# A change to a kernel

A Trainium2 kernel in raw Bass. Each change is traced through the code before it is run; then its result is given, and at the end why.

## The inputs

From the reference program:

~~~python
kernel_name = 'mk_seq_postln_d1_jaxref_r8_0fd8a5'
~~~

The reference program's inputs, by name, type and shape:

~~~text
L0_attn_x: float32 [32, 256, 128]
L0_attn_Ws: float32 [16, 128]
L0_attn_bs: float32 [16]
L0_attn_Wi: float32 [16, 128]
L0_attn_bi: float32 [16]
L0_attn_Wo: float32 [128, 16]
L0_attn_bo: float32 [128]
L0_attn_Wg: float32 [128, 128]
L0_attn_bg: float32 [128]
L0_attn_ln_w: float32 [128]
L0_attn_ln_b: float32 [128]
L0_attn_A: float32 [16, 16]
L0_ffn_gate_w: float32 [8, 128]
L0_ffn_gate_b: float32 [8]
L0_ffn_w1: float32 [8, 128, 176]
L0_ffn_b1: float32 [8, 176]
L0_ffn_w3: float32 [8, 128, 176]
L0_ffn_b3: float32 [8, 176]
L0_ffn_w2: float32 [8, 176, 128]
L0_ffn_b2: float32 [8, 128]
L0_ffn_sw1: float32 [128, 176]
L0_ffn_sb1: float32 [176]
L0_ffn_sw3: float32 [128, 176]
L0_ffn_sb3: float32 [176]
L0_ffn_sw2: float32 [176, 128]
L0_ffn_sb2: float32 [128]
~~~

## The kernel

This version passes the check below. Parts that the changes do not touch are left out, as marked.

~~~python
import concourse.bass as bass
from concourse import mybir
from contextlib import ExitStack
from functools import partial
def rnn_gate_moe_block(nc, x, Ws, bs, Wi, bi, Wo, bo, Wg, bg, ln_w, ln_b, A,
                       gate_w, gate_b, w1, b1, w3, b3, w2, b2, sw1, sb1, sw3, sb3, sw2, sb2, out):
    fp32, bf16, int32 = mybir.dt.float32, mybir.dt.bfloat16, mybir.dt.int32
    ALU, ACT, AX = mybir.AluOpType, mybir.ActivationFunctionType, mybir.AxisListType
    B, S, D = x.shape
    N = A.shape[0]
    E, _, H = w1.shape
    P = 128
    STEPS = 16
    TOK = B * STEPS
    Q = TOK // P
    TILES = S // STEPS
    REST = H - P
    EPS = 1e-5
    FILLER, TAKEN = -2e30, -1e30
    ROUNDER = float(3 * 2 ** 22)
    EARLY = 10
    PAGE, HALF = 2 * P, 2
    PAGES = [-((E * (PAGE - 1) - 2 * TOK * EARLY) // PAGE)]
    PAGES.append((2 * TOK * TILES + E * (PAGE - 1)) // PAGE - PAGES[0])
    PHASES = (EARLY - 1, TILES - 1)
    EARLY_PAGES = (2 * TOK * EARLY + E * (PAGE - 1)) // PAGE
    STRIDE = TOK * TILES + PAGE
    ROW = D + 2
    DEST, GAIN = D, D + 1
    SLOTS_OUT = 2 * TOK * TILES
    W1A, W3A, WB, W2A, W2B, WIDE = 0, P, 2 * P, 3 * P, 4 * P, 5 * P
    BIAS = WB + REST
    REST3 = 64
    ONE, LARGE = 64, 64.0
    AT = dict(load=-56, in_stats=-44, in_rstd=-42, in_scale=-34, in_norm=-23, xnT=-18, xnT_out=-16, gate=-14, gate_out=-12, u=-4,
              ho=16, og=19, ogT=21, x1=23, mid_stats=25, mid_root0=26, mid_root1=27, mid_root2=28,
              mid_norm0=31, mid_norm1=33, second=34, x1T=36, x1T_out=38, logits=42, logits_out=43, shared=39)
    AT_OWN = {
        0: dict(AT, xnT=-19, xnT_out=-17, u=-10, gate=0, gate_out=2),
        1: dict(AT, in_norm=-17, xnT=-12, xnT_out=-11, u=-9, gate=-7, gate_out=-6),
        14: dict(AT, x1=23, mid_stats=24, mid_root0=25, mid_root1=25, mid_root2=26, mid_norm0=27, mid_norm1=28,
                 second=29, x1T=29, x1T_out=30, logits=33, logits_out=33),
        15: dict(AT, og=18, ogT=19, x1=20, mid_stats=20, mid_root0=21, mid_root1=21, mid_root2=22, mid_norm0=23,
                 mid_norm1=24, second=24, x1T=25, x1T_out=26, logits=28, logits_out=28)}
    GROUPS = [(0, 1), (2, 3), (4, 5), (6, 7), (8, 9), (10, 11), (12, 13), (14, 15)]
    ROUTE = dict(top=46, tanh=48, exp=49, score=51, best=53, take=55, choose=57, rank=61, place=63, weigh=66, count=65, table=67, sums=72, passed=75, pages=78, rest=80, scatter=66)
    ROUTE_LATE = {
# ... lines 48 to 51 left out
    RATE = {9: 0.5, 11: 2, 13: 2, 15: 2}
    PAD_AT, PAGES_FROM = 276, 250
    LOOK = 4
    NX, NW, NH, NY, NT, NE, NL, NG, NS, NP, NB = 10, 7, 3, 5, 5, 8, 5, 3, 3, 3, 4
    APART, FILL, AFTER, BETWEEN = 0, 0, 6, 3
    STAGES = ("T", "xT", "w3a", "w1a", "wb", "t3a", "za", "t3b", "zb", "silu", "down", "down_too", "out", "send")
    SPARSE = dict(zip(STAGES, (0, 0, 1, 2, 4, 2, 4, 8, 9, 12, 15, 16, 20, 21)))
    HOLE = dict(zip(STAGES, (0, 0, 1, 1, 2, 2, 3, 3, 4, 5, 7, 7, 9, 10)))
    DENSE = dict(zip(STAGES, (0, 0, 1, 1, 1, 1, 1, 1, 1, 1, 3, 3, 3, 4)))
    def at(what, k):
        return STEPS * k + AT_OWN.get(k, AT)[what]
    def routed(what, b):
        k = GROUPS[b][-1]
        return STEPS * k + ROUTE_LATE.get(k, ROUTE)[what]
    def event(what, n, after=0):
        found = [k for k in range(TILES) if at(what, k) == n - after]
        return found[0] if found else None
    def group(what, n):
        found = [b for b in range(len(GROUPS)) if routed(what, b) == n]
        return found[0] if found else None
    def group_of(k):
        return next(b for b, tiles in enumerate(GROUPS) if k in tiles)
    def closes(b):
        return GROUPS[b][-1] in PHASES
    def phase_of(b):
        return PHASES.index(GROUPS[b][-1])
# ... lines 78 to 95 left out
    UNITS = lay_out_units()
    UNIT_AT = {unit[0]: u for u, unit in enumerate(UNITS)}
    SHARED_UNIT = {unit[2:4]: u for u, unit in enumerate(UNITS) if unit[1] == "shared"}
    UNIT_OF_PAGE = {unit[2]: u for u, unit in enumerate(UNITS) if unit[1] == "page"}
    BASE_PAGE = [0, PAGES[0]]
    LATE = min(k for k in range(TILES) if at("x1T", k) >= STEPS * TILES)
    LATE_GROUP = min(b for b in range(len(GROUPS)) if routed("rank", b) > at("x1", LATE))
    HELD = [(at("x1T", k), at("x1T_out", k) + 1) for k in range(LATE)]
    HELD += [(routed("rank", b), routed("place", b)) for b in range(LATE_GROUP)]
    HELD += [(routed("count", b), routed("table", b)) for b in range(LATE_GROUP) if closes(b)]
    def lay_out_stages():
        slots, pages = [], []
        for n, kind, *rest in UNITS:
            pace = SPARSE if n < STEPS * (TILES - 1) else HOLE if n < PAGES_FROM else DENSE
            slot = {what: n + pace[what] for what in STAGES}
            if kind == "page":
# ... lines 112 to 145 left out
    SLOT = lay_out_stages()
    def stage(what, n):
        return [u for u, slot in enumerate(SLOT) if slot[what] == n]
    def units_at(n, *whats):
        return [u for u, slot in enumerate(SLOT) if any(slot[what] == n for what in whats)]
    def pages_at(what, n):
        return [(u, UNITS[u][2]) for u in stage(what, n) if UNITS[u][1] == "page"]
    def page_start(j):
        return UNITS[UNIT_OF_PAGE[j]][0]
    LOAD_AT = []
# ... lines 156 to 162 left out
    SOON, GAP = 6, 4
    STORED = [SLOT[UNIT_OF_PAGE[j - 1]]["send"] for j in (EARLY_PAGES, sum(PAGES))]
    SUM_AT = {k: STORED[0] + 4 + GAP * k if k < SOON else STORED[1] + 4 + 3 * (k - SOON) for k in range(TILES)}
    SUM_SOON = dict(load=-2, add=0, add_too=1, stats=2, stats_too=3, rstd=5, scale=6, norm0=7, norm1=8, store=10)
    SUM_LAST = dict(load=-5, add=0, fold=1, add_too=2, stats=3, stats_too=3, rstd=4, scale=6, norm0=7, norm1=8, store=9)
    def summed(n, what):
        found = [k for k in range(TILES) if n == SUM_AT[k] + (SUM_SOON if k < SOON else SUM_LAST).get(what, END)]
        return found[0] if found else None
    BEGIN, END = -48, max(SUM_AT.values()) + 14
    def scatters(n):
        found = []
        for b, tiles in enumerate(GROUPS):
            first = routed("scatter", b)
            rate = RATE.get(tiles[-1], 0.5)
            if n >= first:
                found += [(b, i) for i in range(2 * Q * len(tiles)) if n == first + int(i / rate)]
        return found
    xv = x.rearrange("b (k tq q) d -> k b tq (q d)", tq=STEPS // Q, q=Q)
    ov = out.rearrange("b (k tq q) d -> k b tq (q d)", tq=STEPS // Q, q=Q)
    with ExitStack() as ctx:
        def sb(name, shape, dt=fp32):
            return ctx.enter_context(nc.sbuf_tensor(name, shape, dt))
        def pb(name, shape=(P, TOK)):
            return ctx.enter_context(nc.psum_tensor(name, list(shape), fp32))
        def sem(name):
            return ctx.enter_context(nc.semaphore(name))
        xs = nc.dram_tensor("xs", (E * STRIDE + PAGE, ROW), fp32).ap()
        ys = nc.dram_tensor("ys", (SLOTS_OUT + PAGE, D), fp32).ap()
        packed = nc.dram_tensor("packed", (E, P, WIDE), fp32).ap()
# ... lines 192 to 212 left out
        gb = sb("gb", [P, E])
        bgc, lnw, lnb = (vcol[:, i:i + 1] for i in range(3))
        bsc, bic = vcol[0:N, 3:4], vcol[0:N, 4:5]
        weights = sb("weights", [P, E + 1, WIDE])
        xt = [sb(f"xt{i}", [P, Q, D]) for i in range(NT)]
        xn = sb("xn", [P, Q, D])
        xnT = [sb(f"xnT{i}", [D, TOK]) for i in range(2)]
        gth = [sb(f"gth{i}", [D, TOK]) for i in range(NG)]
        hT = [sb(f"hT{i}", [P, TOK]) for i in range(2)]
        og = sb("og", [D, TOK])
        x1r = [sb(f"x1r{i}", [P, Q, D]) for i in range(2)]
        x1 = sb("x1", [P, NE * 2 * Q, ROW])
        x1T = [[sb(f"x1T{h}_{i}", [D, PAGE]) for i in range(n)] for h, n in enumerate((NS, TILES))]
        yb = [sb(f"yb{k}", [P, Q, D]) for k in range(TILES)]
        NORMS = {"in": 2, "mid": 2, "out": 3}
# ... lines 228 to 232 left out
        J = 2 * Q
# ... lines 234 to 265 left out
        FOLD = 3
        ysum = [sb(f"ysum{i}", [P, Q - FOLD, D]) for i in range(2)]
        yo, yn = xt[0:4], [xt[4], xn, x1r[0]]
        pu = [pb(f"pu{i}") for i in range(2)]
        pm = pb("pm")
        pt, p1, p3, ph, py = pb("pt"), pb("p1"), pb("p3"), pb("ph"), pb("py")
        po = [pu[0], pu[1], pm, pt]
        def transposer(k):
            return pt if k < LATE else pu[k % 2]
        def ranker(b):
            return pt if b < LATE_GROUP else pu[LATE % 2]
        vectors_loaded, biases_loaded, rows_zeroed = sem("vectors_loaded"), sem("biases_loaded"), sem("rows_zeroed")
        state_weights_loaded, out_weights_loaded = sem("state_weights_loaded"), sem("out_weights_loaded")
        weights_zeroed, weights_loaded, gate_b_loaded = sem("weights_zeroed"), sem("weights_loaded"), sem("gate_b_loaded")
        biases_ready, packed_stored = sem("biases_ready"), sem("packed_stored")
        id_made, const_made, pool_step, consts_ready = sem("id_made"), sem("const_made"), sem("pool_step"), sem("consts_ready")
        setup_dve, setup_tr = sem("setup_dve"), sem("setup_tr")
        state_weights_ready, out_weights_ready = sem("state_weights_ready"), sem("out_weights_ready")
        x_loaded = [sem(f"x_loaded{i}") for i in range(NT)]
        bn_done = {w: sem(f"bn_done_{w}") for w in ("in", "mid", "out")}
        ve_ready = {w: sem(f"ve_ready_{w}") for w in ("in", "mid", "out")}
        mv_ready = {w: sem(f"mv_ready_{w}") for w in ("in", "mid", "out")}
        pool_r, root_step = {w: sem(f"pool_r_{w}") for w in ("in", "out")}, sem("root_step")
        shift_ready = {w: sem(f"shift_ready_{w}") for w in ("in", "mid", "out")}
        normed = {w: sem(f"normed_{w}") for w in ("in", "mid", "out")}
        xnT_ps, xnT_ready, gate_ps, gate_ready = sem("xnT_ps"), sem("xnT_ready"), sem("gate_ps"), sem("gate_ready")
        h_ps, h_ready, ho_ps, og_ready, ogT_ps = sem("h_ps"), sem("h_ready"), sem("ho_ps"), sem("og_ready"), sem("ogT_ps")
        v_ready, second_copied = sem("v_ready"), [sem(f"second_copied{i}") for i in range(NE)]
        half_kept = [sem(f"half_kept{i}") for i in range(NE)]
        x1T_ps, x1T_ready = sem("x1T_ps"), sem("x1T_ready")
        lg_ps, lg_ready, route_step, th_ready = sem("lg_ps"), sem("lg_ready"), sem("route_step"), sem("th_ready")
        held_ready, rank_ps, place_ready, gain_ready = sem("held_ready"), sem("rank_ps"), sem("place_ready"), sem("gain_ready")
        count_ps, table_step, table_ready = sem("count_ps"), sem("table_step"), sem("table_ready")
        ends_ready = sem("ends_ready")
        dest_made, pad_made, pad_stored = sem("dest_made"), sem("pad_made"), sem("pad_stored")
        xs_scattered = [sem(f"xs_scattered{b}") for b in range(len(GROUPS))]
        xp_loaded, wp_loaded = [sem(f"xp_loaded{i}") for i in range(NX)], [sem(f"wp_loaded{i}") for i in range(NW)]
        xpT_ps, xpT_ready, w3_ps = sem("xpT_ps"), sem("xpT_ready"), sem("w3_ps")
        t3a_ready, t3b_ready = sem("t3a_ready"), sem("t3b_ready")
        za_ready, zb_ready, hid_ready, down_ps = sem("za_ready"), sem("zb_ready"), sem("hid_ready"), sem("down_ps")
        w1_ps, wb_ps = sem("w1_ps"), sem("wb_ps")
        evacuated, y_scattered = sem("evacuated"), [sem(f"y_scattered{i}") for i in range(NY)]
        yl_loaded, ysum_ready, yo_ready = [sem(f"yl_loaded{i}") for i in range(NL)], sem("ysum_ready"), sem("yo_ready")
        po_ps = sem("po_ps")
        out_stored = [sem(f"out_stored{i}") for i in range(3)]
        consts_set = sem("consts_set")
        block = ctx.enter_context(nc.Block())
        def wait(eng, s, v):
            if v > 0:
                eng.wait_ge(s, v)
        def step_cols(t):
            tq, q = divmod(t, Q)
            return slice(q * P + tq, (q + 1) * P, STEPS // Q)
        def x1_rows(k, c):
            first = (k % NE) * 2 * Q + c * Q
            return x1[:, first:first + Q, 0:D]
        def summed_rows(i, q):
            return po[i % 4][:, q * D:(q + 1) * D] if q < FOLD and i >= SOON else yo[i % 4][:, q, :]
        def of_sum(k):
            return slice(FOLD if k >= SOON else 0, Q)
        def kept_of(k):
            return len(range(k, APART - 1, -NE))
        def x1T_half(k, h):
            return x1T[h][k if h else k % NS][:, :]
        def scattered(b):
            return 16 * 2 * Q * len(GROUPS[b])
        TABLE, ROOT, THIRD = 23, 8, 0.375 ** 0.5
        b_of_phase = [group_of(k) for k in PHASES]
        IDLE = {-19: 12, -10: 4}
        GUESS = float(0x5f3759df)
        def page_done(j):
            return 32 * (j // NY + 1)
        @block.sync
        def _(sp):
            def one_row(v):
                return v.rearrange("(a d) -> a d", a=1)
            def load_x(k):
                if k >= NT:
                    sp.wait_ge(v_ready, k - NT + 1)
                sp.dma_start(xt[k % NT][:, :, :].rearrange("p q d -> p (q d)"), xv[k]).then_inc(x_loaded[k % NT], 16)
            load_x(0)
            for dst, src in ((ws_t, Ws), (wi_t, Wi), (a_t, A), (wg_t, Wg)):
                sp.dma_start(dst[:, :], src).then_inc(state_weights_loaded, 16)
            load_x(1)
            sp.wait_ge(rows_zeroed, 1)
            for dst, src in ((wo_t[:, :], Wo), (gw_t[:, :], gate_w), (woT[N:N + 1, :], one_row(bo))):
                sp.dma_start(dst, src).then_inc(out_weights_loaded, 16)
            load_x(2)
            for r, at, width, src, ssrc in ((0, 0, P, b1[:, 0:P], sb1[0:P]), (1, 0, P, b3[:, 0:P], sb3[0:P]),
                                            (2, 0, REST, b1[:, P:H], sb1[P:H]), (3, REST3, REST, b3[:, P:H], sb3[P:H])):
                sp.dma_start(brow[r * (E + 1):r * (E + 1) + E, at:at + width], src).then_inc(biases_loaded, 16)
                sp.dma_start(brow[r * (E + 1) + E:(r + 1) * (E + 1), at:at + width], one_row(ssrc)).then_inc(biases_loaded, 16)
            sp.dma_start(gb[:, :], gate_b.partition_broadcast(P)).then_inc(gate_b_loaded, 16)
            for k in range(3, NT):
                load_x(k)
            sp.wait_ge(weights_zeroed, 1)
# ... lines 362 to 370 left out
            def pads():
                sp.wait_ge(ends_ready, 1)
                for e in range(0, E, 2):
                    end = sp.value_load(page_end[0:1, e:e + 1], min_val=e * STRIDE, max_val=e * STRIDE + TOK * TILES)
                    sp.dma_start(xs[bass.ds(end, PAGE), :].rearrange("(p h) f -> p (h f)", h=HALF),
                                 pad[:, :, :].rearrange("p h f -> p (h f)")).then_inc(pad_stored, 16)
# ... lines 377 to 435 left out
        def _(g):
# ... lines 437 to 458 left out
            def rsqrt(w, turn):
                i = turn % NORMS[w]
                g.wait_ge(ve_ready[w], turn + 1)
                wait(g, normed[w], turn - NORMS[w] + 1)
                g.tensor_tensor(out=rstd[w][i][:, :], in0=ve[w][i][:, :], in1=neghalf[:, :], op=ALU.pow).then_inc(pool_r[w], 1)
# ... lines 464 to 476 left out
            def scatter_out(j):
                g.wait_ge(evacuated, UNIT_OF_PAGE[j] + 1)
                for h in range(HALF):
                    g.indirect_dma_start(out=ys[:, :],
                                         out_offset=bass.IndirectOffsetOnAxis(ap=xp[j % NX][:, h, DEST:DEST + 1].bitcast(int32), axis=0),
                                         in_=yp[j % NY][:, h, :], in_offset=None,
                                         bounds_check=SLOTS_OUT - 1, oob_is_err=False).then_inc(y_scattered[j % NY], 16)
            for n in range(BEGIN, END):
# ... lines 485 to 496 left out
                for b, i in scatters(n):
                    if i and n < STEPS * TILES:
                        g.wait_ge(h_ready, n)
                    scatter_in(b, i)
# ... lines 501 to 506 left out
        def _(act):
# ... lines 508 to 512 left out
            def normalize(w, turn, src, dst, groups):
                i = turn % NORMS[w]
                act.wait_ge(shift_ready[w], turn + 1)
                for q in groups:
                    ins = nc.scalar.activation(dst[:, q, :], src(q), ACT.Identity, scale=rstd[w][i][:, q:q + 1],
                                               bias=shift[w][i][:, q:q + 1])
                if groups[-1] == Q - 1:
                    ins.then_inc(normed[w], 1)
            def pads():
                act.wait_ge(ends_ready, 1)
                for e in range(1, E, 2):
                    end = act.value_load(page_end[0:1, e:e + 1], min_val=e * STRIDE, max_val=e * STRIDE + TOK * TILES)
                    act.dma_start(xs[bass.ds(end, PAGE), :].rearrange("(p h) f -> p (h f)", h=HALF),
                                  pad[:, :, :].rearrange("p h f -> p (h f)")).then_inc(pad_stored, 16)
            def bias_of(u, col, height, base=0):
                if UNITS[u][1] == "shared":
                    return weights[base:base + height, E, BIAS + col:BIAS + col + 1]
                return wp[UNITS[u][2] % NW][base:base + height, BIAS + col:BIAS + col + 1]
            def third_a(u):
                wait(act, za_ready, u - 1)
                act.wait_ge(w3_ps, u + 1)
                nc.scalar.activation(t3a[u % 2][:, :], p3[:, 0:PAGE], ACT.Identity, bias=bias_of(u, 1, P)).then_inc(t3a_ready, 1)
            def third_b(u):
                wait(act, zb_ready, u - 1)
                act.wait_ge(wb_ps, u + 1)
                nc.scalar.activation(t3b[u % 2][:, :], ph[REST3:REST3 + REST, 0:PAGE], ACT.Identity,
                                     bias=bias_of(u, 3, REST, REST3)).then_inc(t3b_ready, 1)
            def silu(u):
                wait(act, down_ps, u - NH + 1)
                act.wait_ge(za_ready, u + 1)
                act.wait_ge(zb_ready, u + 1)
                nc.scalar.activation(hid[u % NH][:, :], z[u % 2][:, :], ACT.Silu).then_inc(hid_ready, 1)
            for n in range(BEGIN, END):
                if n == at("xnT_out", 0):
                    act.wait_ge(state_weights_ready, 1)
                if 0 <= n < STEPS * TILES:
                    k, t = divmod(n, STEPS)
                    c = step_cols(t)
                    act.wait_ge(h_ps, n + 1)
                    nc.scalar.activation(hT[k % 2][0:N, c], pu[k % 2][0:N, c], ACT.Tanh, bias=bu[:, 0:1]).then_inc(h_ready, 1)
                for q in range(Q):
                    k = event("in_norm", n, q)
                    if k is not None:
                        wait(act, xnT_ps, k)
                        normalize("in", k, lambda q: xt[k % NT][:, q, :], xn, (q,))
                for h in range(2):
                    cols = slice(h * PAGE, (h + 1) * PAGE)
                    k = event("xnT_out", n, h)
                    if k is not None:
                        act.wait_ge(xnT_ps, k + 1)
                        ins = nc.scalar.activation(xnT[k % 2][:, cols], pm[:, cols], ACT.Identity, scale=lnw, bias=lnb)
                        if h:
                            ins.then_inc(xnT_ready, 1)
                    k = event("gate_out", n, h)
                    if k is not None:
                        act.wait_ge(gate_ps, k + 1)
                        wait(act, og_ready, k - NG + 1)
                        ins = nc.scalar.activation(gth[k % NG][:, cols], pm[:, cols], ACT.Tanh, scale=0.5, bias=bgh[:, 0:1])
                        if h:
                            ins.then_inc(gate_ready, 1)
                    k = event("x1T_out", n, h)
                    if k is not None:
                        act.wait_ge(x1T_ps, k + 1)
                        if k >= NS and h == 0:
                            act.wait_ge(lg_ps, k - NS + 1)
                            act.wait_ge(wb_ps, SHARED_UNIT[k - NS, 0] + 1)
                        ins = nc.scalar.activation(x1T_half(k, h), transposer(k)[:, cols], ACT.Identity)
                        if h:
                            ins.then_inc(x1T_ready, 1)
                if n == PAD_AT + 1:
                    pads()
                b = group("tanh", n)
                if b is not None:
                    act.wait_ge(route_step, 22 * b + 2)
                    j = Q * len(GROUPS[b])
                    nc.scalar.activation(ex8["th"][:, 0:j, :], ex8["ls"][:, 0:j, :], ACT.Tanh, scale=0.125).then_inc(th_ready, 1)
                for u, j in pages_at("xT", n):
                    act.wait_ge(xpT_ps, j + 1)
                    if j >= NP:
                        act.wait_ge(wb_ps, UNIT_OF_PAGE[j - NP] + 1)
                    nc.scalar.activation(xpT[j % NP][:, :], pt[:, 0:PAGE], ACT.Identity).then_inc(xpT_ready, 1)
                for u in units_at(n, "t3a", "t3b", "silu"):
                    if SLOT[u]["t3a"] == n:
                        third_a(u)
                    if SLOT[u]["t3b"] == n:
                        third_b(u)
                    if SLOT[u]["silu"] == n:
                        silu(u)
                for h in range(2):
                    k = summed(n, f"norm{h}")
                    if k is not None:
                        i = k
                        if h == 0:
                            wait(act, out_stored[i % 3], 16 * (i // 3))
# ... lines 607 to 609 left out
        def _(v):
            count_of = [0]
            def link(ins):
                count_of[0] += 1
                ins.then_inc(setup_dve, 1)
                v.wait_ge(setup_dve, count_of[0])
# ... lines 616 to 623 left out
            link(nc.vector.memset(hT[1][:, :], 1.0))
            link(nc.vector.memset(hT[1][0:N, step_cols(STEPS - 1)], 0.0))
            def sum_weights():
                v.wait_ge(state_weights_loaded, 16 * 4)
                link(tt(out=wsi_t[:, :], in0=ws_t[:, :], in1=wi_t[:, :], op=ALU.add))
            def state_weights():
                v.wait_ge(setup_tr, 1)
                t = p1
                link(nc.vector.tensor_copy(vcol[:, :], t[:, 320:352]))
                tt(out=bu[:, :], in0=bsc, in1=bic, op=ALU.add)
                nc.vector.tensor_scalar(out=bgh[:, :], in0=bgc, scalar1=0.5, scalar2=None, op0=ALU.mult)
                nc.vector.tensor_copy(wsiT[:, 0:N], t[:, 0:N])
                nc.vector.tensor_copy(wgT[:, :], t[:, 144:144 + D])
                nc.vector.tensor_copy(aT[0:N, 0:N], t[0:N, 272:272 + N]).then_inc(state_weights_ready, 1)
# ... lines 638 to 655 left out
            def expert_biases():
                v.wait_ge(weights_loaded, 16 * 14)
                v.wait_ge(setup_tr, 3)
                nc.vector.tensor_scalar(out=weights[ONE:ONE + 1, :, W2B:W2B + D], in0=weights[ONE:ONE + 1, :, W2B:W2B + D],
                                        scalar1=1.0 / LARGE, scalar2=None, op0=ALU.mult)
                nc.vector.tensor_copy(weights[:, :, BIAS:BIAS + 4],
                                      ph[:, 0:4 * (E + 1)].rearrange("p (r e) -> p e r", r=4)).then_inc(biases_ready, 1)
            def moments(w, src, turn, parts=(0, 1)):
# ... lines 664 to 678 left out
                else:
                    wait(v, pool_r[w], turn - NORMS[w] + 1)
                    nc.vector.tensor_scalar(out=ve[w][i][:, :], in0=mv[w][i][:, :, 1], scalar1=EPS, scalar2=None,
                                            op0=ALU.add).then_inc(ve_ready[w], 1)
            def scale(w, turn):
                i = turn % NORMS[w]
                v.wait_ge(pool_r[w], turn + 1)
                wait(v, normed[w], turn - NORMS[w] + 1)
                nc.vector.scalar_tensor_tensor(out=shift[w][i][:, :], in0=mv[w][i][:, :, 0], scalar=-1.0,
                                               in1=rstd[w][i][:, :], op0=ALU.mult, op1=ALU.mult).then_inc(shift_ready[w], 1)
            def mid_root(k, part):
                y, ve_ = rstd["mid"][k % 2][:, :], ve["mid"][k % 2][:, :]
                def then(step):
                    v.wait_ge(root_step, ROOT * k + step)
# ... lines 693 to 714 left out
            def columns(b):
                return Q * len(GROUPS[b])
            def across(t):
                return t.unsqueeze(2).to_broadcast([P, t.shape[1], E])
            def chained(b, step):
                if step:
                    v.wait_ge(route_step, 22 * b + step)
            def route_top(b):
                j = columns(b)
                v.wait_ge(lg_ready, GROUPS[b][-1] + 1)
                nc.vector.tensor_reduce(out=row["max"][:, 0:j], in_=lg[b % 2][:, 0:j, :], op=ALU.max, axis=AX.X).then_inc(route_step, 1)
                chained(b, 1)
                tt(out=ex8["ls"][:, 0:j, :], in0=lg[b % 2][:, 0:j, :], in1=across(row["max"][:, 0:j]), op=ALU.subtract).then_inc(route_step, 1)
# ... lines 728 to 754 left out
            def route_best(b):
                j = columns(b)
                chained(b, 11)
                for i in range(j):
                    ins = nc.vector.max(out=top[:, i, :], in_=bz[:, i, 0:E])
                ins.then_inc(route_step, 1)
                chained(b, 12)
                nc.vector.tensor_copy(best[:, 0:j, 0:2], top[:, 0:j, 0:2]).then_inc(route_step, 1)
            def route_take(b):
                j = columns(b)
                chained(b, 13)
                for i in range(j):
                    ins = nc.vector.match_replace(out=taken[:, i, :], in_to_replace=best[:, i, :], in_values=bz[:, i, :], imm_value=TAKEN)
                ins.then_inc(route_step, 1)
# ... lines 769 to 800 left out
                def twice(t):
                    return t.unsqueeze(1).to_broadcast([P, 2, j, E])
# ... lines 803 to 812 left out
            def tabled(step):
                v.wait_ge(table_step, step)
            def pages_of(src, dst, shift, step):
                tabled(step)
                nc.vector.tensor_scalar(out=over[:, :], in0=src, scalar1=1.0 / PAGE, scalar2=shift * (PAGE - 1) / (2 * PAGE),
                                        op0=ALU.mult, op1=ALU.add).then_inc(table_step, 1)
                tabled(step + 1)
                nc.vector.tensor_scalar(out=whole[:, :], in0=over[:, :], scalar1=ROUNDER, scalar2=None, op0=ALU.add).then_inc(table_step, 1)
                tabled(step + 2)
                nc.vector.tensor_scalar(out=dst, in0=whole[:, :], scalar1=-ROUNDER, scalar2=float(PAGE),
                                        op0=ALU.add, op1=ALU.mult).then_inc(table_step, 1)
            def counted(c):
                v.wait_ge(count_ps, c + 1)
                nc.vector.tensor_copy(count[:, :], ranker(b_of_phase[c])[0:1, J * E:J * E + E]).then_inc(table_step, 1)
            def sums(c, rows, step):
                e = E * (c + 1)
                tabled(step)
                tt(out=prod[:, 0:e, 0:e], in0=lower[:, 0:e, 0:e], in1=rows.unsqueeze(1).to_broadcast([1, e, e]), op=ALU.mult).then_inc(table_step, 1)
                tabled(step + 1)
                nc.vector.tensor_reduce(out=upto[:, 0:e], in_=prod[:, 0:e, 0:e], op=ALU.add, axis=AX.X).then_inc(table_step, 1)
            def pass_pages(c, step):
                e, n = E * (c + 1), PAGES[c]
                tabled(step)
                tt(out=passed[c][:, :, :], in0=at_f[:, 0:n].unsqueeze(2).to_broadcast([1, n, e]),
                   in1=upto[:, 0:e].unsqueeze(1).to_broadcast([1, n, e]), op=ALU.is_ge).then_inc(table_step, 1)
            def jump_pages(c, step):
                e, n = E * (c + 1), PAGES[c]
                tabled(step)
                nc.vector.tensor_reduce(out=expert_f[:, 0:n], in_=passed[c][:, :, :], op=ALU.add, axis=AX.X).then_inc(table_step, 1)
                tt(out=jump[c][:, :, :], in0=passed[c][:, :, :], in1=skip[:, 0:e].unsqueeze(1).to_broadcast([1, n, e]), op=ALU.mult).then_inc(table_step, 1)
            def land_pages(c, step):
                n = PAGES[c]
                tabled(step)
                nc.vector.tensor_reduce(out=first_f[:, 0:n], in_=jump[c][:, :, :], op=ALU.add, axis=AX.X).then_inc(table_step, 1)
                tabled(step + 1)
                tt(out=first_f[:, 0:n], in0=first_f[:, 0:n], in1=at_f[:, 0:n], op=ALU.add).then_inc(table_step, 1)
# ... lines 849 to 878 left out
            def table_passed(c):
                if c == 0:
                    pass_pages(0, 9)
                    tt(out=done[:, 0:E], in0=room[:, :], in1=rounded[:, :], op=ALU.min).then_inc(table_step, 1)
                    jump_pages(0, 11)
                else:
                    pass_pages(1, TABLE + 11)
                    jump_pages(1, TABLE + 12)
# ... lines 887 to 915 left out
            def packed_of(u):
                return weights[:, E, :] if UNITS[u][1] == "shared" else wp[UNITS[u][2] % NW][:, :]
            def gate_a(u):
                wait(v, hid_ready, u - 1)
                v.wait_ge(t3a_ready, u + 1)
                v.wait_ge(w1_ps, u + 1)
                nc.vector.scalar_tensor_tensor(out=z[u % 2][:, 0:PAGE], in0=p1[:, 0:PAGE], scalar=packed_of(u)[:, BIAS:BIAS + 1],
                                               in1=t3a[u % 2][:, :], op0=ALU.add, op1=ALU.mult).then_inc(za_ready, 1)
            def gate_b(u):
                v.wait_ge(t3b_ready, u + 1)
                nc.vector.scalar_tensor_tensor(out=z[u % 2][0:REST, PAGE:2 * PAGE], in0=ph[0:REST, 0:PAGE],
                                               scalar=packed_of(u)[0:REST, BIAS + 2:BIAS + 3],
                                               in1=t3b[u % 2][:, :], op0=ALU.add, op1=ALU.mult).then_inc(zb_ready, 1)
            def result(u):
                v.wait_ge(down_ps, u + 1)
                y = py[:, 0:PAGE].rearrange("p (h d) -> p h d", h=HALF)
                if UNITS[u][1] == "shared":
                    k, half = UNITS[u][2:4]
                    v.wait_ge(normed["mid"], k + 1)
                    qs = slice(half * HALF, (half + 1) * HALF)
                    if half == 1 and k >= APART:
                        v.wait_ge(half_kept[k % NE], 16 * kept_of(k))
                        own = yb[k][:, qs, :]
                    else:
                        own = x1_rows(k, 0)[:, qs, :]
                    tt(out=yb[k][:, qs, :], in0=y, in1=own, op=ALU.add).then_inc(evacuated, 1)
                else:
                    j = UNITS[u][2]
                    if j >= NY:
                        v.wait_ge(y_scattered[j % NY], page_done(j - NY))
                    tt(out=yp[j % NY][:, :, :], in0=y, in1=xp[j % NX][:, :, GAIN].unsqueeze(2).to_broadcast([P, HALF, D]),
                       op=ALU.mult).then_inc(evacuated, 1)
            for n in range(BEGIN, END):
                if n == -35:
                    sum_weights()
                if n == -33:
                    state_weights()
                for h in range(2):
                    k = event("in_stats", n, h)
                    if k is not None:
                        v.wait_ge(x_loaded[k % NT], 16 * (k // NT + 1))
                        moments("in", lambda q: xt[k % NT][:, q, :], k, (h,))
                k = event("in_scale", n)
                if k is not None:
                    scale("in", k)
                if n == -1:
                    other_weights()
                if n == 10:
                    expert_biases()
                k = event("og", n)
                if k is not None:
                    v.wait_ge(ho_ps, k + 1)
                    v.wait_ge(gate_ready, k + 1)
                    nc.vector.scalar_tensor_tensor(out=og[:, :], in0=gth[k % NG][:, :], scalar=1.0, in1=pu[k % 2][:, :],
                                                   op0=ALU.add, op1=ALU.mult).then_inc(og_ready, 1)
                k = event("x1", n)
                if k is not None:
                    v.wait_ge(ogT_ps, k + 1)
                    wait(v, normed["mid"], k - 1)
                    nc.vector.scalar_tensor_tensor(out=x1r[k % 2][:, :, :], in0=xt[k % NT][:, :, :], scalar=4.0,
                                                   in1=pu[k % 2][:, :].rearrange("p (q d) -> p q d", q=Q),
                                                   op0=ALU.mult, op1=ALU.add).then_inc(v_ready, 1)
                k = event("mid_stats", n)
                if k is not None:
                    v.wait_ge(v_ready, k + 1)
                    moments("mid", lambda q: x1r[k % 2][:, q, :], k)
                for part in range(3):
                    k = event(f"mid_root{part}", n)
                    if k is not None:
                        mid_root(k, part)
                for h in range(2):
                    k = event(f"mid_norm{h}", n)
                    if k is not None:
                        if k >= NE:
                            v.wait_ge(xs_scattered[group_of(k - NE)], scattered(group_of(k - NE)))
                            v.wait_ge(second_copied[k % NE], 16 * (k // NE))
                            if k - NE >= APART:
                                v.wait_ge(half_kept[k % NE], 16 * kept_of(k - NE))
                        v.wait_ge(root_step, ROOT * (k + 1))
                        for q in (2 * h, 2 * h + 1):
                            ins = nc.vector.tensor_scalar(out=x1_rows(k, 0)[:, q, :], in0=x1r[k % 2][:, q, :],
                                                          scalar1=mv["mid"][k % 2][:, q, 0:1],
                                                          scalar2=rstd["mid"][k % 2][:, q:q + 1], op0=ALU.subtract, op1=ALU.mult)
                        if h:
                            ins.then_inc(normed["mid"], 1)
                k = event("logits_out", n)
                if k is not None:
                    v.wait_ge(lg_ps, k + 1)
                    b = group_of(k)
                    t = GROUPS[b].index(k)
                    nc.vector.tensor_copy(lg[b % 2][:, t * Q:(t + 1) * Q, :],
                                          pm[:, 0:Q * E].rearrange("p (q e) -> p q e", q=Q)).then_inc(lg_ready, 1)
                for what, part in (("top", route_top), ("exp", route_exp), ("score", route_score), ("best", route_best),
                                   ("take", route_take), ("choose", route_choose), ("place", route_place), ("weigh", route_weigh)):
                    b = group(what, n)
                    if b is not None:
                        part(b)
# ... lines 1013 to 1049 left out
                if k is not None:
                    i = k
                    moments("out", lambda q: summed_rows(i, q), i, (1,))
                k = summed(n, "scale")
                if k is not None:
                    scale("out", k)
        @block.tensor
        def _(pe):
# ... lines 1058 to 1065 left out
            def other_weights():
                pe.wait_ge(out_weights_loaded, 16 * 3)
                nc.tensor.transpose(p3[0:N, 16:16 + D], wo_t[:, :], ident[:, :])
                nc.tensor.transpose(p3[:, 288:288 + E], gw_t[:, :], ident[0:E, 0:E]).then_inc(setup_tr, 1)
                pe.wait_ge(biases_loaded, 16 * 8)
                nc.tensor.transpose(ph[:, 0:4 * (E + 1)], brow[:, :], ident[0:4 * (E + 1), 0:4 * (E + 1)]).then_inc(setup_tr, 1)
            def four_transposes(bank, src, s):
                for q in range(Q):
                    ins = nc.tensor.transpose(bank[:, q * P:(q + 1) * P], src(q), ident[:, :])
                ins.then_inc(s, 1)
            def rank(b):
# ... lines 1077 to 1081 left out
                flat = sel[:, 0:groups, :].rearrange("p j e -> p (j e)")
                bank = ranker(b)
                nc.tensor.matmul(bank[:, 0:w], tri[:, :], flat, start=True, stop=False, skip_group_check=True)
                nc.tensor.matmul(bank[:, 0:w], ones[:, :], region[:, :].unsqueeze(1).to_broadcast([P, groups, E]),
                                 start=False, stop=False, skip_group_check=True)
                if b:
                    nc.tensor.matmul(bank[:, 0:w], ones[:, :], held[1 - b % 2][:, :].unsqueeze(1).to_broadcast([P, groups, E]),
                                     start=False, stop=False, skip_group_check=True)
                for s in range(1, groups):
                    ins = nc.tensor.matmul(bank[:, s * E:w], ones[:, :], flat[:, 0:w - s * E], start=False, stop=(s == groups - 1),
                                           skip_group_check=True)
                ins.then_inc(rank_ps, 1)
            def unit_of(u):
                kind, a, g = UNITS[u][1:4]
                if kind == "shared":
                    return weights[:, E, :], x1T_half(a, g)
                return wp[a % NW][:, :], xpT[a % NP][:, :]
            def up_w3(u):
                kind, a = UNITS[u][1:3]
                w, src = unit_of(u)
                if u == 0:
                    pe.wait_ge(biases_ready, 1)
                if kind == "shared":
                    pe.wait_ge(x1T_ready, a + 1)
                else:
                    pe.wait_ge(wp_loaded[a % NW], 16 * (a // NW + 1))
                    pe.wait_ge(xpT_ready, a + 1)
                wait(pe, t3a_ready, u)
                nc.tensor.matmul(p3[:, 0:PAGE], w[:, W3A:W3A + P], src, start=True, stop=True).then_inc(w3_ps, 1)
            def up_w1(u):
                w, src = unit_of(u)
                wait(pe, za_ready, u)
                nc.tensor.matmul(p1[:, 0:PAGE], w[:, W1A:W1A + P], src, start=True, stop=True).then_inc(w1_ps, 1)
            def up_rest(u):
                w, src = unit_of(u)
                wait(pe, zb_ready, u)
                nc.tensor.matmul(ph[:, 0:PAGE], w[:, WB:WB + P], src, start=True, stop=True).then_inc(wb_ps, 1)
            def down(u, h):
                w = unit_of(u)[0]
                wait(pe, evacuated, u)
                pe.wait_ge(hid_ready, u + 1)
                o = py[:, h * D:(h + 1) * D]
                nc.tensor.matmul(o, hid[u % NH][:, h * P:(h + 1) * P], w[:, W2A:W2A + D], start=True, stop=False)
                ins = nc.tensor.matmul(o, hid[u % NH][:, PAGE + h * P:PAGE + (h + 1) * P], w[:, W2B:W2B + D], start=False, stop=True)
                if h == HALF - 1:
                    ins.then_inc(down_ps, 1)
            def first_after(what, then, k):
                return sum(at(what, i) < at(then, k) for i in range(TILES))
            def transposer_free(n):
                wait(pe, x1T_ready, sum(at("x1T", k) < n for k in range(LATE)))
                wait(pe, place_ready, sum(routed("rank", b) < n for b in range(LATE_GROUP)))
                if any(routed("count", b) < n for b in range(LATE_GROUP) if closes(b)):
                    pe.wait_ge(table_step, 1)
                wait(pe, xpT_ready, sum(slot["T"] < n for slot, unit in zip(SLOT, UNITS) if unit[1] == "page"))
            def late_bank_free(n):
                pe.wait_ge(v_ready, LATE + 1)
                if at("x1T", LATE) < n:
                    pe.wait_ge(x1T_ready, LATE + 1)
                wait(pe, place_ready, sum(routed("rank", b) < n for b in range(len(GROUPS))))
            def hold_clock(times):
                for _ in range(times):
                    nc.tensor.matmul(py[:, 0:PAGE], ones[:, :], ones[:, :].unsqueeze(1).to_broadcast([P, HALF, P]), start=True, stop=True)
            def last_sum(k):
# ... lines 1145 to 1153 left out
                wait(pe, normed["out"], i - 3)
                bank = po[i % 4][:, 0:FOLD * D].rearrange("p (q d) -> p q d", q=FOLD)
                nc.tensor.matmul(bank, ident[:, :], yl[i % NL][:, 0:FOLD, 0, :], start=True, stop=False)
                nc.tensor.matmul(bank, ident[:, :], yl[i % NL][:, 0:FOLD, 1, :], start=False, stop=False)
                nc.tensor.matmul(bank, ident[:, :], yb[k][:, 0:FOLD, :], start=False, stop=True).then_inc(po_ps, 1)
            first_down = SLOT[0]["down"]
            for n in range(BEGIN, END):
                if n < first_down:
                    hold_clock(IDLE.get(n, 0) if n < 0 else 2 if n < 16 else 1)
                if n == 1:
                    other_weights()
                if 0 <= n < STEPS * TILES:
                    k, t = divmod(n, STEPS)
                    before = hT[k % 2 if t else 1 - k % 2][:, step_cols((t - 1) % STEPS)]
                    wait(pe, h_ready, n)
                    nc.tensor.matmul(pu[k % 2][:, step_cols(t)], aT[:, :], before, start=False, stop=True,
                                     skip_group_check=True).then_inc(h_ps, 1)
                for u in units_at(n, "down", "down_too"):
                    if SLOT[u]["down"] == n:
                        down(u, 0)
                    if SLOT[u]["down_too"] == n:
                        down(u, 1)
                k = event("xnT", n)
                if k is not None:
                    pe.wait_ge(normed["in"], k + 1)
                    wait(pe, lg_ready, first_after("logits", "xnT", k))
                    wait(pe, gate_ready, first_after("gate", "xnT", k))
                    four_transposes(pm, lambda q: xn[:, q, :], xnT_ps)
                k = event("gate", n)
                if k is not None:
                    pe.wait_ge(xnT_ready, k + 1)
                    nc.tensor.matmul(pm[:, 0:PAGE], wgT[:, :], xnT[k % 2][:, 0:PAGE], start=True, stop=True)
                k = event("gate", n, 1)
                if k is not None:
                    nc.tensor.matmul(pm[:, PAGE:TOK], wgT[:, :], xnT[k % 2][:, PAGE:TOK], start=True, stop=True).then_inc(gate_ps, 1)
                k = event("u", n)
                if k is not None:
# ... lines 1191 to 1193 left out
                    wait(pe, v_ready, k - 1)
                    nc.tensor.matmul(pu[k % 2][:, 0:PAGE], wsiT[:, :], xnT[k % 2][:, 0:PAGE], start=True, stop=True, skip_group_check=True)
                k = event("u", n, 1)
                if k is not None:
                    nc.tensor.matmul(pu[k % 2][:, PAGE:TOK], wsiT[:, :], xnT[k % 2][:, PAGE:TOK], start=False, stop=True, skip_group_check=True)
                k = event("ho", n)
                if k is not None:
                    pe.wait_ge(h_ready, STEPS * (k + 1))
                    if k == 0:
                        pe.wait_ge(out_weights_ready, 1)
                    nc.tensor.matmul(pu[k % 2][:, 0:PAGE], woT[:, :], hT[k % 2][:, 0:PAGE], start=True, stop=True)
                k = event("ho", n, 1)
                if k is not None:
                    nc.tensor.matmul(pu[k % 2][:, PAGE:TOK], woT[:, :], hT[k % 2][:, PAGE:TOK], start=True, stop=True).then_inc(ho_ps, 1)
                k = event("ogT", n)
                if k is not None:
                    pe.wait_ge(og_ready, k + 1)
                    four_transposes(pu[k % 2], lambda q: og[:, q * P:(q + 1) * P], ogT_ps)
                k = event("x1T", n)
                if k is not None:
# ... lines 1214 to 1222 left out
                if k is not None:
# ... lines 1224 to 1226 left out
                    for q in range(Q):
                        ins = nc.tensor.matmul(pm[:, q * E:(q + 1) * E], x1T_half(k, q // HALF)[:, q % HALF * P:(q % HALF + 1) * P], gwT[:, :],
                                               start=True, stop=True, skip_group_check=True)
                    ins.then_inc(lg_ps, 1)
# ... lines 1231 to 1262 left out
_INS = ["x", "Ws", "bs", "Wi", "bi", "Wo", "bo", "Wg", "bg", "ln_w", "ln_b", "A"]
_FFN = ["gate_w", "gate_b", "w1", "b1", "w3", "b3", "w2", "b2", "sw1", "sb1", "sw3", "sb3", "sw2", "sb2"]
def kernel(**inputs):
# ... lines 1266 to 1271 left out
    for name in [f"L0_attn_{n}" for n in _INS] + [f"L0_ffn_{n}" for n in _FFN]:
        a = _np.ascontiguousarray(inputs[name])
        arrays[f"in_{name}"] = a
        args.append(nc.dram_tensor(f"in_{name}", a.shape, _mybir.dt.from_np(a.dtype), kind="ExternalInput").ap())
    shape = arrays["in_L0_attn_x"].shape
    args.append(nc.dram_tensor("out", shape, _mybir.dt.float32, kind="ExternalOutput").ap())
# ... lines 1278 to 1281 left out
~~~

## The check

Each version is built for the chip and then run in the instruction-level simulator with its race detector on. The run must end, and the outputs must be finite and agree with the reference within bounds. A version can fail by a data race, a semaphore race, a deadlock, NaN or inf, wrong values, a read of memory that it has not written, or a refusal by the build. The simulator fills memory that was never written with NaN and refuses most reads of bytes that still belong to an earlier tile.

## Change 1, to the kernel above

~~~diff
--- before.py
+++ after.py
@@ -315,7 +315,11 @@
                 eng.wait_ge(s, v)
         def step_cols(t):
             tq, q = divmod(t, Q)
-            return slice(q * P + tq, (q + 1) * P, STEPS // Q)
+            return slice(q * P + tq * B, q * P + (tq + 1) * B)
+        def by_step(cols):
+            return cols.rearrange("d (q t b) -> d q t b", t=STEPS // Q, b=B)
+        def by_row(cols):
+            return cols.rearrange("d (q b t) -> d q t b", t=STEPS // Q, b=B)
         def x1_rows(k, c):
             first = (k % NE) * 2 * Q + c * Q
             return x1[:, first:first + Q, 0:D]
@@ -560,7 +564,7 @@
                     k = event("xnT_out", n, h)
                     if k is not None:
                         act.wait_ge(xnT_ps, k + 1)
-                        ins = nc.scalar.activation(xnT[k % 2][:, cols], pm[:, cols], ACT.Identity, scale=lnw, bias=lnb)
+                        ins = nc.scalar.activation(by_step(xnT[k % 2][:, cols]), by_row(pm[:, cols]), ACT.Identity, scale=lnw, bias=lnb)
                         if h:
                             ins.then_inc(xnT_ready, 1)
                     k = event("gate_out", n, h)
@@ -966,7 +970,7 @@
                 if k is not None:
                     v.wait_ge(ho_ps, k + 1)
                     v.wait_ge(gate_ready, k + 1)
-                    nc.vector.scalar_tensor_tensor(out=og[:, :], in0=gth[k % NG][:, :], scalar=1.0, in1=pu[k % 2][:, :],
+                    nc.vector.scalar_tensor_tensor(out=by_row(og[:, :]), in0=by_step(gth[k % NG][:, :]), scalar=1.0, in1=by_step(pu[k % 2][:, :]),
                                                    op0=ALU.add, op1=ALU.mult).then_inc(og_ready, 1)
                 k = event("x1", n)
                 if k is not None:
~~~

### Trace

1. The hunks in order.
- `step_cols(t)` returns a run of B columns instead of a slice with step `STEPS // Q`. It indexes `hT[0/1]` and `pu[0/1]`. Two views, `by_step` and `by_row`, are added.
- `xnT_out` on ScalarE writes `xnT[k % 2]` through `by_step` and reads `pm` through `by_row`.
- `og` on VectorE writes `og` through `by_row` and reads `gth[k % NG]` and `pu[k % 2]` through `by_step`.
- No semaphore, buffer or loop slot changes.

2. Sizes. The gate matmul writes `pm[:, PAGE:TOK]` after `0:PAGE`, with PAGE = 256. `mid_norm` writes q = 0..3, so Q = 4, TOK = 512, B = 32 and STEPS // Q = 4. `pu[k % 2]` viewed as `"p (q d)"` with q = 4 gives D = 128. One PSUM tensor is 512 fp32, one bank.

3. Does `by_row` describe the columns the transposes produce? `xv` is `"b (k tq q) d -> k b tq (q d)"`, so partition = 4b + tq and time = 4·tq + q. `four_transposes` puts slice q at `q*P`, so the `pm` column is 128q + 4b + tq. `by_row` splits `(q b t)` with b = 32, t = 4, giving 128q + 4b + t. They agree. The old slice, starting at 128q + tq with step 4, named the same set.

4. New `step_cols`. For t = 0: q = 0, tq = 0, columns 0:32. For t = 1: q = 1, 128:160. For t = 6: tq = 1, q = 2, 288:320. For t = 15: 480:512. The sixteen runs are disjoint and cover 512 columns. `by_step` gives 128q + 32t + b, exactly those runs.

5. Are the halves whole groups? In `xnT_out`, `cols` is 0:256 or 256:512. Each splits as 2·4·32, so q is inferred as 2 and no element crosses a half. Input and output both have shape [128, 2, 4, 32]. Element (q, t, b) goes from 128q + 4b + t to 128q + 32t + b inside the same half, so all bytes of `xnT` are still written before the increment at h = 1.

6. Every printed consumer of the new order. `gate` multiplies `xnT` column by column into `pm`; `gate_out` copies with unchanged columns into `gth`: step order. `u` writes `pu` from `xnT`: step order. The recurrence at n = 0 reads `hT[1]` at `step_cols(15)` = 480:512, which the setup memset zeroes through the same function, and accumulates into `pu[0]` 0:32. ScalarE writes `hT[0]` 0:32; n = 1 reads it and adds at 128:160. At n = 16 the read is `hT[0]` 480:512, written at n = 15. `ho` keeps columns: step order.

7. Back to row order. `og` takes (q, t, b) from `gth` and `pu` at 128q + 32t + b and writes `og` at 128q + 4b + t. `ogT` then transposes 128-column slices, so partition 4b + tq meets `xt` in the same layout in `x1`. The restoration is complete before any token reaches `x1r`, the router or the store.

8. Could accumulation bits be disturbed? `u` clears the bank with `start=True` on the first half, the second half overwrites on clear bits, and the steps add on set bits. All 512 columns are written before the steps, so the narrower column run still lands on set bits. By the Trainium skill's PSUM page the bits are tracked per quadrant and column; a different choice of columns changes nothing.

9. Are the operands legal? Each view adds only free dimensions, leaving partition first as the Trainium skill's SBUF page requires. There are three free dimensions: steps 128, 1, 4 for `by_row`. `twice` already builds a [P, 2, j, E] operand, three free dimensions, though its consuming instruction is not printed. VectorE has one PSUM input, `pu`. Writes are fp32 into SBUF. Offsets are multiples of four bytes. A step of 4 in PSUM costs speed, not correctness.

10. Ordering. The `xnT` write still follows `xnT_ps`, `og` still follows `ho_ps` and `gate_ready`, and the recurrence still alternates `h_ps` and `h_ready`. Footprints per whole instruction are identical for `xnT`, `pm`, `og` and `gth`; the step footprints are ordered by that chain. No in-place permutation occurs, since source and destination are different tensors. The lines left out before `u` hold unseen waits that are untouched.

11. Forecast: a pass. The riskiest access is the permuted `og` write; `four_transposes(pu[k % 2], lambda q: og[:, q * P:(q + 1) * P], ogT_ps)` reads it in row order, matching `xt`. Remaining doubt is the builder's acceptance of three free dimensions in `scalar_tensor_tensor`.

Verdict before the run: it passes the check (chance of passing: 90 in 100).

### Result

The version was refused by the build.

~~~text
AssertionError: scalar_tensor_tensor: out lowers to [[512, 128], [128, 4], [1, 4], [4, 32]], which has 3 free dimensions of more than one element; the compiler back end takes at most two besides the partition dimension (contiguous dimensions merge: slice or rearrange the operand so that they do, or issue one scalar_tensor_tensor per outer index) (the compiler back end: "ScalarTensorTensor instruction requires 2D or 3D inputs")
  line 1282, in kernel: rnn_gate_moe_block(nc, *args)
  line 613, in rnn_gate_moe_block: @block.vector
  line 973, in _: nc.vector.scalar_tensor_tensor(out=by_row(og[:, :]), in0=by_step(gth[k % NG][:, :]), scalar=1.0, in1=by_step(pu[k % 2][:, :]),
~~~

## Trying a fix

The build refuses `out=by_row(og[:, :])` of the `og` instruction. Step 11 names this as a doubt, but step 9 accepts it. In `[[512, 128], [128, 4], [1, 4], [4, 32]]` the first pair is the row step and 128 partitions. The others are q (step 128, 4), t (step 1, 4) and b (step 4, 32), and no neighbouring pair merges in that order. `scalar_tensor_tensor` takes two free dimensions. Change 1 replaced the flat `og[:, :]`. Reordering q and b would merge the output but leave both inputs with three dimensions. A repair must drop q: one instruction per 128-column slice, with the increment on the last. The `xnT_out` activation has three free dimensions too, but the scalar block was built before line 613 without refusal, so it stays.

~~~diff
--- before.py
+++ after.py
@@ -971,6 +971,9 @@
                     v.wait_ge(ho_ps, k + 1)
                     v.wait_ge(gate_ready, k + 1)
-                    nc.vector.scalar_tensor_tensor(out=by_row(og[:, :]), in0=by_step(gth[k % NG][:, :]), scalar=1.0, in1=by_step(pu[k % 2][:, :]),
-                                                   op0=ALU.add, op1=ALU.mult).then_inc(og_ready, 1)
+                    for q in range(Q):
+                        part = slice(q * P, (q + 1) * P)
+                        ins = nc.vector.scalar_tensor_tensor(out=by_row(og[:, part]), in0=by_step(gth[k % NG][:, part]), scalar=1.0,
+                                                             in1=by_step(pu[k % 2][:, part]), op0=ALU.add, op1=ALU.mult)
+                    ins.then_inc(og_ready, 1)
                 k = event("x1", n)
                 if k is not None:
~~~

Each slice leaves q at size 1, so the output keeps only t and b, and both inputs are contiguous runs of 128. The four slices cover all 512 columns with the same mapping. `og_ready` still rises once per tile, on the last instruction, as `normed["mid"]` does after its loop. The remaining risk is the tensor block, built after the vector block and not yet reached, or a left-out user of the old column order. Chance of passing: 88 in 100.

The patched version passed the check.

The run confirms that both the sliced `og` write and the three-free-dimension `xnT_out` activation get through the build, and that the outputs agree; the patched version was not run on a chip. The patch cures the fault for the check and keeps all of change 1. It gives up the single instruction: `og` takes four, with `og_ready` on the last. The sentence "A repair must drop q" in the try is too strong: one instruction per t would also keep the limit, with q and b as the two free dimensions of both inputs and merged in the output. No other printed line needs the same mend.

## Why change 1 failed

The deciding rule comes from the message: for `scalar_tensor_tensor`, the compiler back end takes at most two free dimensions of more than one element after contiguous ones merge. Before the change, `og[:, :]`, `gth[k % NG][:, :]` and `pu[k % 2][:, :]` were whole rows of 512 columns, one free dimension each, so the limit was never near.

On a chip. The build refuses this version, so no program exists and nothing reaches a chip.

The trace in hindsight. Step 9 went wrong. It wrote out the three steps of `by_row` and then accepted them because "`twice` already builds a [P, 2, j, E] operand". That compared a view's rank with an operand's limit, without knowing which instruction consumes the view. Another instruction need not share the limit: the patched version passes with the `xnT_out` activation still reading three free dimensions of `pm`. The printed calls of `scalar_tensor_tensor` were the better comparison. `x1` uses `"p (q d) -> p q d"`, two free dimensions at most, and none of the printed calls before the change shows three unmerged. That is a warning, though the limit itself is stated only by the message.

Step 11 named this doubt, yet put the permuted `og` write first and gave the pass 90 in 100. Steps 3 to 7 hold: the permutation and its inverse agree, and the patched version keeps both and passes. Step 8's conclusion about the bits also holds.

To carry over. When a change gives an operand of `scalar_tensor_tensor` a new view, write out its [step, count] pairs, merge the contiguous ones, and check that at most two free dimensions are left; a rank that another instruction takes does not settle it.
